# Second message layer rewritten as paired 64-row matmuls over two PSUM banks, with PSUM slots moved from the first-layer pool to the shared bank pool

A Trainium2 kernel in Tile, reviewed for correctness before it was run.

## The reference

~~~python
import numpy as np
import jax
import jax.numpy as jnp
def _softmax(x, axis=-1):
    return jax.nn.softmax(x, axis=axis)
def _gelu(x):
    return jax.nn.gelu(x, approximate=True)
def _silu(x):
    return jax.nn.silu(x)
def _sigmoid(x):
    return jax.nn.sigmoid(x)
def _layernorm(x, axis=-1, eps=1e-05):
    m = jnp.mean(x, axis=axis, keepdims=True)
    v = jnp.var(x, axis=axis, keepdims=True)
    return (x - m) / jnp.sqrt(v + eps)
def _scatter_add(tgt, idx, src, axis=0):
    return tgt.at[idx].add(src)
def _segment_sum(src, seg, n):
    return jax.ops.segment_sum(src, seg, n)
kernel_name = 'mk_gnn_resnorm_d1_gnn_r8_42d599'
def setup_inputs(seed: int=0):
    np.random.seed(seed)
    _w = jnp.asarray
    def _rec_inputs():
        import jax
        import jax.numpy as jnp
        _gk = jax.random.key(seed)
        x = -0.000202 + 1 * jax.random.normal(jax.random.fold_in(_gk, 1), (6250, 128), jnp.float32)
        src = jax.random.randint(jax.random.fold_in(_gk, 2), (100000,), 0, 6250, jnp.int32)
        dst = jnp.minimum((6250 * jax.random.uniform(jax.random.fold_in(_gk, 3), (100000,)) ** 2.0).astype(jnp.int32), 49999)
        _o = jnp.argsort(dst, stable=True)
        src = src[_o]
        dst = dst[_o]
        return (x, src, dst)
    x, src, dst = _rec_inputs()
    def _L0_gnn_setup():
        import jax, jax.numpy as jnp
        import numpy as np
        N_NODES = 6250
        N_EDGES = 100000
        NODE_DIM = 128
        HIDDEN = 256
        def _glorot(key, shape):
            fan_in, fan_out = (shape[0], shape[1])
            lim = np.sqrt(6.0 / (fan_in + fan_out)).astype(np.float32)
            return jax.random.uniform(key, shape, jnp.float32, -lim, lim)
        key = jax.random.key(seed)
        ks = jax.random.split(key, 12)
        node_features = jax.random.normal(ks[0], (N_NODES, NODE_DIM), jnp.float32)
        edge_index = jax.random.randint(ks[1], (2, N_EDGES), 0, N_NODES, jnp.int64)
        return {'node_features': node_features, 'edge_index': edge_index, 'Wm1': _glorot(ks[2], (2 * NODE_DIM, HIDDEN)), 'bm1': jnp.zeros((HIDDEN,), jnp.float32), 'Wm2': _glorot(ks[3], (HIDDEN, HIDDEN)), 'bm2': jnp.zeros((HIDDEN,), jnp.float32), 'Wm3': _glorot(ks[4], (HIDDEN, NODE_DIM)), 'bm3': jnp.zeros((NODE_DIM,), jnp.float32), 'Wn1': _glorot(ks[5], (2 * NODE_DIM, HIDDEN)), 'bn1': jnp.zeros((HIDDEN,), jnp.float32), 'Wn2': _glorot(ks[6], (HIDDEN, NODE_DIM)), 'bn2': jnp.zeros((NODE_DIM,), jnp.float32)}
    _L0_gnn_all = _L0_gnn_setup()
    _L0_gnn_in = {k: v for k, v in _L0_gnn_all.items() if k in ('Wm1', 'bm1', 'Wm2', 'bm2', 'Wm3', 'bm3', 'Wn1', 'bn1', 'Wn2', 'bn2')}
    del _L0_gnn_all
    return {'x': x, 'src': src, 'dst': dst, 'L0_gnn_Wm1': _L0_gnn_in['Wm1'], 'L0_gnn_bm1': _L0_gnn_in['bm1'], 'L0_gnn_Wm2': _L0_gnn_in['Wm2'], 'L0_gnn_bm2': _L0_gnn_in['bm2'], 'L0_gnn_Wm3': _L0_gnn_in['Wm3'], 'L0_gnn_bm3': _L0_gnn_in['bm3'], 'L0_gnn_Wn1': _L0_gnn_in['Wn1'], 'L0_gnn_bn1': _L0_gnn_in['bn1'], 'L0_gnn_Wn2': _L0_gnn_in['Wn2'], 'L0_gnn_bn2': _L0_gnn_in['bn2']}
def reference(x, src, dst, L0_gnn_Wm1, L0_gnn_bm1, L0_gnn_Wm2, L0_gnn_bm2, L0_gnn_Wm3, L0_gnn_bm3, L0_gnn_Wn1, L0_gnn_bn1, L0_gnn_Wn2, L0_gnn_bn2):
    import jax
    import jax.numpy as jnp
    def _L0_gnn_ref(node_features, edge_index, Wm1, bm1, Wm2, bm2, Wm3, bm3, Wn1, bn1, Wn2, bn2):
        import jax, jax.numpy as jnp
        import numpy as np
        N_NODES = 6250
        N_EDGES = 100000
        NODE_DIM = 128
        HIDDEN = 256
        def _glorot(key, shape):
            fan_in, fan_out = (shape[0], shape[1])
            lim = np.sqrt(6.0 / (fan_in + fan_out)).astype(np.float32)
            return jax.random.uniform(key, shape, jnp.float32, -lim, lim)
        num_nodes = node_features.shape[0]
        row, col = (edge_index[0], edge_index[1])
        msg_in = jnp.concatenate([node_features[row], node_features[col]], axis=-1)
        h = jax.nn.relu(msg_in @ Wm1 + bm1)
        h = jax.nn.relu(h @ Wm2 + bm2)
        messages = h @ Wm3 + bm3
        agg = jax.ops.segment_sum(messages, col, num_segments=num_nodes)
        count = jax.ops.segment_sum(jnp.ones((messages.shape[0],), messages.dtype), col, num_segments=num_nodes)
        agg = agg / jnp.clip(count, 1.0)[:, None]
        node_in = jnp.concatenate([node_features, agg], axis=-1)
        upd = jax.nn.relu(node_in @ Wn1 + bn1) @ Wn2 + bn2
        return node_features + upd
    edge_index = jnp.stack([src, dst])
    x = _layernorm(x + _L0_gnn_ref(x, edge_index, L0_gnn_Wm1, L0_gnn_bm1, L0_gnn_Wm2, L0_gnn_bm2, L0_gnn_Wm3, L0_gnn_bm3, L0_gnn_Wn1, L0_gnn_bn1, L0_gnn_Wn2, L0_gnn_bn2), axis=-1)
    return x
_drawn_inputs = setup_inputs
def setup_inputs(seed=0):
    import zlib
    import numpy as np
    out = dict(_drawn_inputs(seed))
    spreads = {'L0_gnn_bm1': (0.0, 0.79),
     'L0_gnn_bm2': (0.0, 0.382),
     'L0_gnn_bm3': (0.0, 0.382),
     'L0_gnn_bn1': (0.0, 0.1),
     'L0_gnn_bn2': (0.0, 0.1)}
    factors = {}
    for name, (base, spread) in spreads.items():
        noise = np.random.default_rng([zlib.crc32(name.encode()), seed]).standard_normal(out[name].shape)
        drawn = base * np.exp(spread * noise) if base else spread * noise
        out[name] = jnp.asarray(drawn.astype(out[name].dtype))
    for name, factor in factors.items():
        out[name] = (out[name] * factor).astype(out[name].dtype)
    return out
~~~

## The kernel before

This version passed the check below.

Parts that the change does not touch are left out, as marked.

~~~python
import math
from contextlib import ExitStack
import concourse.bass as bass
import concourse.tile as tile
from concourse import mybir
from concourse.bass import ds
from concourse.masks import make_identity
from concourse._compat import with_exitstack
F32 = mybir.dt.float32
BF16 = mybir.dt.bfloat16
I32 = mybir.dt.int32
AF = mybir.ActivationFunctionType
ALU = mybir.AluOpType
AX = mybir.AxisListType
ENG = mybir.EngineType
PSUM = bass.MemoryType.PSUM
DRAM = bass.MemoryType.DRAM
P = 128
EPS = 1e-5
NONE = 16384
WN = 32
WB = 21
LATE = 6
HALVES = 54 - LATE
PAIRS = 80 - LATE
XS = 1
B_FIRST = 4
B_EARLY = 8
B_FROM = 10
# ... lines 30 to 47 left out
):
    nc = tc.nc
    N, D = x.shape
    E = src.shape[0]
    H = wm1.shape[1]
    HC = H // P
    GT = 4
    GE = GT * P
    HE = 2 * P
    NG = -(-E // GE)
    NGF = E // GE
    LAST = E - NGF * GE
    LT = -(-LAST // P)
    NT = -(-N // P)
    NTF = N // P
    NPAD = NT * P
    NQ = 2 * WN
    R = NG // 2
# ... lines 66 to 70 left out
    NACC = N + WN
    LE = LATE * 2 * GE
    GL = NG - 2 * LATE
    assert (E - LE) % 16 == 0 and GL % 4 == 0
    REGIONS = ((0, PAIRS, 2), (PAIRS, R - LATE, 1), (R - LATE, R, 2))
# ... lines 76 to 80 left out
    const = ctx.enter_context(tc.tile_pool(name="const", bufs=1))
    dram = ctx.enter_context(tc.tile_pool(name="dram", bufs=1, space=DRAM))
    srcT = const.tile([P, NG, GT], I32, name="srcT")
    srcX = const.tile([P, 2 * XS, GT], I32, name="srcX")
    srcP = const.tile([P, 4, GT], I32, name="srcP")
    dloc = const.tile([P, NG, GT], F32, name="dloc")
    starts_i = const.tile([WN + 1, NG * GT], I32, name="starts_i")
    tilei, uniti = starts_i[0:1], starts_i[WN:WN + 1]
    morei = const.tile([1, NG], I32, name="morei")
    again_i = const.tile([1, 1], I32, name="again_i")
    RT = 2 * GT
    least = const.tile([R, RT], F32, name="least")
    ints = const.tile([R, RT + 2], I32, name="ints")
    x_sb = const.tile([P, NT, D], F32, name="x_sb")
    xT = const.tile([P, NT * P], F32, name="xT")
    acc = const.tile([P, HC + 1, NACC], F32, name="acc")
    atab = dram.tile([NT * P, H], F32, name="atab")
    btab = dram.tile([NPAD, 3, H], BF16, name="btab")
    reltab = dram.tile([2, NG, HE], BF16, name="reltab")
    dpad = dram.tile([NG * GE], I32, name="dpad")
    basetab = dram.tile([NG * GT], F32, name="basetab")
    idle = const.tile([P, HE], BF16, name="idle")
    nc.vector.memset(idle, 0.0)
    ident = const.tile([P, P], F32, name="ident")
    make_identity(nc, ident)
    iota_n = const.tile([P, 1, WN], F32, name="iota_n")
    nc.gpsimd.iota(iota_n, pattern=[[0, 1], [1, WN]], base=0, channel_multiplier=0,
                   allow_small_or_imprecise_dtypes=True)
    iota_b = const.tile([P, 1, WN], F32, name="iota_b")
    nc.vector.tensor_copy(iota_b, iota_n)
    nc.vector.memset(iota_b[:, :, WB:], 4.0 * NONE)
    row_i = const.tile([P, 1], I32, name="row_i")
    nc.gpsimd.iota(row_i, pattern=[[0, 1]], base=0, channel_multiplier=1)
    in_pairs = const.tile([R, 1], F32, name="in_pairs")
    in_halves = const.tile([R, 1], F32, name="in_halves")
    late = const.tile([R, 1], F32, name="late")
# ... lines 117 to 120 left out
    NB = 2 * P
# ... lines 122 to 127 left out
    ended = const.tile([R, 1], F32, name="ended")
    nc.vector.memset(ended, 0.0)
    made = const.tile([R, 1], F32, name="made")
    nc.vector.tensor_scalar(made, row_i[:R], float(P), float(-P - WB - 1), op0=ALU.mult, op1=ALU.add)
    nc.vector.tensor_scalar(made, made, float(B_FIRST * P - WB - 1), float(N - 1), op0=ALU.max, op1=ALU.min)
    p_i = const.tile([P, 1], I32, name="p_i")
# ... lines 134 to 137 left out
    iota_p = const.tile([P, 1], F32, name="iota_p")
    past = const.tile([P, 1], F32, name="past")
# ... lines 140 to 142 left out
    row_of = const.tile([P, 1], F32, name="row_of")
# ... lines 144 to 149 left out
    eps = const.tile([P, 1], F32, name="eps")
    nc.vector.memset(eps, EPS)
    zero = const.tile([P, 1], F32, name="zero")
# ... lines 153 to 160 left out
    w1 = const.tile([P, 2, H], F32, name="w1")
    w2 = const.tile([P, HC, H], F32, name="w2")
    w3 = const.tile([P, HC, D], F32, name="w3")
    b1 = const.tile([P, HC], F32, name="b1")
    b2 = const.tile([P, HC], F32, name="b2")
    nb2 = const.tile([P, 1, H], F32, name="nb2")
    b3 = const.tile([P, 1], F32, name="b3")
    b23 = const.tile([P, 1], F32, name="b23")
    bu1 = const.tile([P, HC], F32, name="bu1")
    wu1 = const.tile([P, 2, H], F32, name="wu1")
    wu2 = const.tile([P, HC, D], F32, name="wu2")
    bu2 = const.tile([P, 1, D], F32, name="bu2")
    x_flat = x_sb.rearrange("p t d -> p (t d)")
    NH = GT * (H + 1)
    h2s = [x_flat[:, k * NH:(k + 1) * NH].rearrange("p (j h) -> p j h", j=GT) for k in range(4)]
    SPARE = 4 * NH
# ... lines 177 to 189 left out
    AT = 2 * NACC
    dst_f = scratch(AT + 5 * 2 * GE, 2 * GE, R).rearrange("r (s e) -> r s e", s=2)
    BT = 2 * GE * (XS + 1)
# ... lines 193 to 227 left out
    ld = edge.enter_context(tc.tile_pool(name="ld", bufs=4, side="right"))
    halves = [slice(h * NQ, (h + 1) * NQ) for h in range(2)]
    def places(q):
        rb = ld.tile([P, 4, HE], BF16, name="places", bufs=2)
# ... lines 232 to 235 left out
    with tc.tile_pool(name="prep", bufs=1) as prep, tc.tile_pool(name="pp", bufs=3, space=PSUM) as pp, tc.tile_pool(
        name="pb", bufs=5, space=PSUM
    ) as pb:
        src_i, dst_i = (scratch(AT + k * 2 * GE, 2 * GE, R).bitcast(I32) for k in range(2))
# ... lines 240 to 242 left out
        HEAD = 2 * XS * GT
        src_h = prep.tile([HEAD, P], I32, name="src_h")
        src_hf = prep.tile([HEAD, P], F32, name="src_hf")
# ... lines 246 to 266 left out
        with nc.allow_non_contiguous_dma(reason="a bias, one value a partition"):
            nc.scalar.dma_start(b1, bm1.rearrange("(c p) -> p c", p=P))
        nc.sync.dma_start(nb2[:, 0, :], bm2.rearrange("(o h) -> o h", o=1).to_broadcast([P, H]))
        nc.sync.dma_start(w2, wm2.rearrange("(k p) h -> p k h", p=P))
        nc.vector.memset(xT[:, N:], 0.0)
        most = prep.tile([R, RT], F32, name="most")
        span_i = prep.tile([R, RT], I32, name="span_i")
        more = prep.tile([R, 2, RT], F32, name="more")
        offs = prep.tile([R, 2, RT], F32, name="offs")
        first_of = prep.tile([R, RT], F32, name="first_of")
        worst = prep.tile([R, 2, 2], F32, name="worst")
        def by_tile(ap):
            return ap.rearrange("r (k e) -> r k e", e=P)
        def index_work():
            nc.vector.tensor_reduce(least, by_tile(dst_i), AX.X, ALU.min)
            nc.vector.tensor_scalar(least, least, made, None, op0=ALU.min)
            yield
            nc.vector.scalar_tensor_tensor(real, dst_i, float(N), dst_i, op0=ALU.is_lt, op1=ALU.mult)
            yield
            nc.vector.tensor_reduce(most, by_tile(real), AX.X, ALU.max)
            yield
            nc.vector.tensor_tensor(most, most, least, op=ALU.max)
            nc.vector.tensor_sub(most, most, least)
            nc.vector.tensor_scalar(span_i, most, 5.0, 0.0, op0=ALU.subtract, op1=ALU.max)
            nc.vector.tensor_scalar(span_i, span_i, 4, None, op0=ALU.logical_shift_right)
            nc.vector.tensor_copy(more[:, 0], span_i)
            pair, unit = offs[:, 0], offs[:, 1]
            even = least.rearrange("r (k o) -> r k o", o=2)
            nc.vector.tensor_tensor(pair.rearrange("r (k o) -> r k o", o=2), even,
                                    even[:, :, :1].to_broadcast([R, GT, 2]), op=ALU.subtract)
            nc.vector.tensor_scalar(unit, pair, in_pairs, None, op0=ALU.mult)
            nc.vector.tensor_scalar(pair, pair, in_halves, None, op0=ALU.mult)
            nc.vector.tensor_sub(first_of, least, pair)
            yield
            nc.vector.tensor_tensor(by_tile(rel.bitcast(BF16)[:, :2 * GE]), by_tile(dst_i),
                                    first_of.rearrange("r (k o) -> r k o", o=1).to_broadcast([R, RT, P]),
                                    op=ALU.subtract)
            nc.sync.dma_start(reltab.rearrange("h (r s) e -> r s h e", s=2),
# ... lines 305 to 312 left out
            nc.vector.tensor_add(first_of, most, pair)
            nc.vector.scalar_tensor_tensor(over, over, float(WB - WN), first_of, op0=ALU.add, op1=ALU.max)
            nc.vector.tensor_scalar(over, over, float(WB - 1), None, op0=ALU.subtract)
            nc.vector.scalar_tensor_tensor(over, unit, -1.0, over, op0=ALU.mult, op1=ALU.max)
            nc.vector.scalar_tensor_tensor(over, pair, -1.0, over, op0=ALU.mult, op1=ALU.max)
            nc.vector.tensor_scalar(first_of, least, ended, -1.0, op0=ALU.subtract, op1=ALU.mult)
            nc.vector.tensor_tensor(over, over, first_of, op=ALU.max)
            nc.vector.scalar_tensor_tensor(first_of, most, 1.0 - WN, least, op0=ALU.add, op1=ALU.add)
            nc.vector.scalar_tensor_tensor(over, first_of, late, over, op0=ALU.mult, op1=ALU.max)
            nc.vector.tensor_reduce(worst, more.rearrange("r t (s j) -> r t s j", s=2), AX.X, ALU.max)
            nc.vector.tensor_scalar(worst[:, 1], worst[:, 1], 0.0, 1.0, op0=ALU.max, op1=ALU.min)
            nc.vector.tensor_copy(ints[:, :RT], least)
            nc.vector.scalar_tensor_tensor(ints[:, RT:], worst[:, 0], 1.0, worst[:, 1], op0=ALU.add, op1=ALU.mult)
            nc.vector.tensor_sub(unit, least, unit)
            nc.vector.scalar_tensor_tensor(unit.rearrange("r (s j) -> r s j", s=2),
                                           worst[:, 1].rearrange("r (s o) -> r s o", o=1).to_broadcast([R, 2, GT]),
                                           4.0 * NONE, unit.rearrange("r (s j) -> r s j", s=2),
                                           op0=ALU.mult, op1=ALU.add)
            yield
            nc.vector.tensor_tensor(by_tile(dst_f.rearrange("r s e -> r (s e)")), by_tile(dst_i),
                                    unit.rearrange("r (k o) -> r k o", o=1).to_broadcast([R, RT, P]),
                                    op=ALU.subtract)
        order = ExitStack()
# ... lines 336 to 338 left out
        BLOCKS = -(-NT // 4)
        a_rows = [scratch(NACC + k * GT * H, GT * H).rearrange("p (i h) -> p i h", i=GT) for k in range(NACC // (GT * H))]
        def heads():
            ph = pp.tile([P, HEAD], F32, name="ph", tag="pp")
            nc.tensor.transpose(ph, src_hf, ident[:HEAD, :HEAD])
            nc.vector.tensor_copy(srcX.rearrange("p g j -> p (g j)"), ph)
            for g in range(2 * XS):
                for j in range(GT):
                    nc.gpsimd.indirect_dma_start(
                        out=x_rows[g][:, j, :], out_offset=None, in_=x[:, :],
                        in_offset=bass.IndirectOffsetOnAxis(ap=srcX[:, g, j:j + 1], axis=0))
        def products(t0, m, k):
            pbt = pb.tile([P, 2, H], F32, name="pbt")
            for a in range(m):
                nc.tensor.matmul(pbt[:, a, :], xT[:, (t0 + a) * P:(t0 + a + 1) * P], w1[:, k, :],
                                 start=True, stop=True)
            return pbt
        def a_table(t0, copy, rows):
# ... lines 357 to 361 left out
        def turn(t0):
            m = min(4, NT - t0)
            pt = pp.tile([P, 4, P], F32, name="pt", tag="pp")
            for i in range(m):
                n = min(P, N - (t0 + i) * P)
                nc.tensor.transpose(pt[:, i, :n], x_sb[:n, t0 + i, :], ident[:n, :n])
            w = min(m * P, N - t0 * P)
            cut = 2 * P if t0 == 0 else w
# ... lines 370 to 372 left out
        def source_columns(s):
            ps = pp.tile([P, GT, R], F32, name="ps", tag="pp")
            for j in range(GT):
                nc.tensor.transpose(ps[:, j, :], src_f[:, s * GE + j * P:s * GE + (j + 1) * P], ident[:R, :R])
            nc.vector.tensor_copy(srcT.rearrange("p (r s) j -> p s j r", s=2)[:, s], ps)
        def x_turn(g):
            px, xt = pp.tile([P, GT * P], F32, name="px", tag="pp"), x_turned[g % 2]
            for j in range(GT):
                nc.tensor.transpose(px[:, j * P:(j + 1) * P], x_rows[g][:, j, :], ident)
            (nc.vector.tensor_copy if g % 2 else nc.scalar.copy)(xt, px)
            return xt
        busy = pp.tile([P, 2, HE], F32, name="busy", tag="pp")
        for k in range(14):
            nc.tensor.matmul(busy[:, k % 2], idle[:, :P], idle, start=True, stop=True)
        turn(0)
        heads()
        for k in range(4):
            nc.tensor.matmul(busy[:, k % 2], idle[:, :P], idle, start=True, stop=True)
        work = index_work()
        for i in range(BLOCKS):
            tiles = range(4 * i, min(4 * i + 4, NT), 2)
            rows = a_rows[i % len(a_rows)]
            for n, t0 in enumerate(tiles):
                if n == (i == 0) and i + 1 < BLOCKS:
                    turn(4 * i + 4)
                a_table(t0, nc.vector.tensor_copy if n else nc.scalar.copy, rows)
            for _ in range(0 if i < 1 else 1):
                next(work, None)
            a_store(4 * i, rows)
            if i == BLOCKS - 5:
                first_rows()
            if BLOCKS - 4 <= i < BLOCKS - 2:
                source_columns(i - BLOCKS + 4)
        for _ in work:
            pass
        assert XS == 1 and B_FIRST == 4 and B_EARLY == 8
        xts = {g: x_turn(g) for g in range(2 * XS)}
        nc.vector.tensor_scalar(nb2, nb2, -1.0, None, op0=ALU.mult)
        first_places = places(0)
        early = [(t0, products(t0, 2, 1), b_rows, rest) for t0, rest in zip(range(0, B_FIRST, 2), (b_rest, b_more))]
        for last in (False, True):
            for parts in early:
                b_term(*parts, last)
    def late_loads():
        nc.sync.dma_start(w3, wm3.rearrange("(k p) h -> p k h", p=P))
        nc.sync.dma_start(wu1, wn1.rearrange("(k p) h -> p k h", p=P))
        with nc.allow_non_contiguous_dma(reason="a bias, one value a partition"):
            nc.sync.dma_start(b2, bm2.rearrange("(c p) -> p c", p=P))
            nc.sync.dma_start(b3, bm3.rearrange("(c p) -> p c", p=P))
            nc.sync.dma_start(bu1, bn1.rearrange("(c p) -> p c", p=P))
        nc.sync.dma_start(wu2, wn2.rearrange("(k p) h -> p k h", p=P))
    with edge, tc.tile_pool(name="wk", bufs=2) as wk, tc.tile_pool(
        name="p1", bufs=2, space=PSUM
    ) as p1, tc.tile_pool(name="p2", bufs=4, space=PSUM) as p2:
        h2s.append(wk.tile([P, GT, H + 1], F32, name="h2_more", bufs=1))
        for t in h2s:
            nc.vector.memset(t[:, :, H:], 1.0)
        def bank():
            return p2.tile([P, 2, H], F32, name="bank")
        def flat_bank():
            return bank().rearrange("p t h -> p (t h)")
        def gather(idx):
            ag = ld.tile([P, GT, H], F32, name="rows")
            for j in range(GT):
                nc.gpsimd.indirect_dma_start(
                    out=ag[:, j, :], out_offset=None, in_=atab[:, :],
                    in_offset=bass.IndirectOffsetOnAxis(ap=idx[:, j:j + 1], axis=0))
            return ag
        def fetch(firsts, nk):
            bw = ld.tile([P, 2, H], BF16, name="terms", bufs=6)
            for j in range(0, len(firsts), 2 // nk):
                terms = btab[ds(firsts[j], WB + 1)].rearrange("n c h -> (n c) h")
                nc.sync.dma_start(bw[halves[j // 2], j % 2, :], terms[:NQ])
            return bw
        def hot_rows(rb):
            oht = wk.tile([P, 2, HE], BF16, name="oht")
            nc.vector.tensor_scalar(oht, rb, iota_p, None, op0=ALU.is_equal)
            return oht
        def hot_nodes(dl, ng, iota):
            oh = wk.tile([P, 2, GT, WN], F32, name="oh", bufs=6)
            nc.vector.tensor_tensor(oh[:, :ng].rearrange("p g j n -> p (g j) n"),
                                    iota.to_broadcast([P, ng * GT, WN]),
                                    dl.rearrange("p (j o) -> p j o", o=1).to_broadcast([P, ng * GT, WN]),
                                    op=ALU.is_equal)
            return oh
        def open_layer(ag, nt, xt=None):
            nh = nt // 2
            ph = p1.tile([P, 2, HC, HE], F32, name="ph")
            for c in range(HC):
                if xt is not None:
                    for h in range(nh):
                        nc.tensor.matmul(ph[:, h, c, :], w1[:, 0, c * P:(c + 1) * P], xt[:, h * HE:(h + 1) * HE],
                                         start=(c == 0), stop=False, skip_group_check=True)
                    continue
                for u in range(GT):
                    for h in range(nh):
                        nc.tensor.matmul(ph[:, h, c, u * NQ:(u + 1) * NQ], ag[halves[h], u, c * P:(c + 1) * P],
                                         ident[halves[h], halves[h]], is_transpose=True,
                                         start=(c == 0 and u == 0), stop=False, skip_group_check=True)
            return ph
        def first_layer(ag, bw, oht, nt, nk, ph=None):
            nh = nt // 2
            if ph is None:
                ph = open_layer(ag, nt)
            n = HE // nk
            for c in range(HC):
                for k in range(nk):
                    for h in range(nh):
                        nc.tensor.matmul(ph[:, h, c, k * n:(k + 1) * n], bw[halves[h], k, c * P:(c + 1) * P],
                                         oht[halves[h], k * n:(k + 1) * n], start=False, stop=True,
                                         skip_group_check=True)
            h1 = wk.tile([P, HC, GE], F32, name="h1", bufs=3)
            for c in range(HC):
                nc.scalar.activation(h1[:, c, :nh * HE].rearrange("p (h e) -> p h e", h=nh), ph[:, :nh, c, :],
                                     AF.Relu, bias=b1[:, c:c + 1])
            return h1
        def second_layer(h1, h2, nt):
            for j0 in range(0, nt, 2):
                ph2 = bank()
                for j in range(j0, j0 + 2):
                    for c in range(HC):
                        nc.tensor.matmul(ph2[:, j - j0, :], h1[:, c, j * P:(j + 1) * P],
                                         w2[:, c, :], start=(c == 0), stop=(c == HC - 1))
                nc.vector.tensor_tensor(h2[:, j0:j0 + 2, :H], ph2, nb2.to_broadcast([P, 2, H]), op=ALU.max)
        def sums(banks):
            pgs = []
            for windows in banks:
                pg = flat_bank()
                for t in range(max(map(len, windows))):
                    for w, tiles in enumerate(windows):
                        oh, h2 = tiles[t]
                        nc.tensor.matmul(pg[w * WN:(w + 1) * WN, :H + 1], oh, h2, start=(t == 0),
                                         stop=(t == len(tiles) - 1), skip_group_check=True)
                pgs.append(pg)
            return pgs
        def part_of(pgs, nts):
            part = wk.tile([P, 2, H + 1], F32, name="part", bufs=1)
            for i, (pg, nt) in enumerate(zip(pgs, nts)):
                nc.scalar.copy(part[:nt * WN, i], pg[:nt * WN, :H + 1])
            return part
        def turned(part, nts):
            pts = [flat_bank()[:, :2 * (HC + 1) * NQ].rearrange("p (g c q) -> p g c q", g=2, q=NQ) for _ in range(2)]
            for i, nt in enumerate(nts):
                for c in range(HC + 1):
                    for h in range(nt // 2):
                        rows = (part[halves[h], i, c * P:(c + 1) * P] if c < HC
                                else part[halves[h], i, H:].to_broadcast([NQ, P]))
                        nc.tensor.matmul(pts[h][:, i, c, :], rows, ident[halves[h], halves[h]], is_transpose=True,
                                         start=True, stop=True, skip_group_check=True)
            return pts
        def add_up(pts, firsts, nts):
# ... lines 524 to 529 left out
        def load_bases(ap, n, engine):
            _, firsts = nc.values_load_multi_w_load_instructions(
                ap[:, :n], engines=(engine,), min_val=0, max_val=N - 1,
                skip_runtime_bounds_check_because="the least of a window's destinations, or that "
                "and further windows, held to the nodes")
            return list(firsts)
        NP = NG // 2
        NTS = [LT if g == GL - 1 else GT for g in range(NG)]
# ... lines 538 to 545 left out
        def units_of(g):
            q, n = g // 2, wide_of[g]
            tiles = [(ohs[q][:, g % 2, j, :], h2s[g % len(h2s)][:, j, :]) for j in range(NTS[g])]
            return [tiles[j:j + n] for j in range(0, NTS[g], n)]
        PIECE = -(-NACC // 8)
        clears = [acc[:, c, k * PIECE:min((k + 1) * PIECE, NACC)] for c in reversed(range(HC + 1)) for k in range(8)]
        def clear(n):
            for k in range(n):
                if k % 2:
                    nc.scalar.copy(clears[0], zero.to_broadcast(list(clears[0].shape)))
                else:
                    nc.vector.memset(clears[0], 0.0)
# ... lines 558 to 577 left out
        def node_stage(k, apart):
            n0, n1 = pieces[k]
            w, n, r = shape_of(k)
            xr = wk.tile([P, 2, D], F32, name="xr")
# ... lines 582 to 588 left out
            for c in range(HC):
                nc.tensor.matmul(pmt[:, :w], w3[:, c, :], acc[:, c, n0:n1], start=(c == 0), stop=(c == HC - 1))
            by_i = agg.rearrange("p (i n) -> p i n", i=n)
            nc.vector.scalar_tensor_tensor(by_i, strided(acc[:, HC, n0:n1], k), b23, strided(pmt[:, :w], k),
                                           op0=ALU.mult, op1=ALU.add)
            nc.vector.tensor_mul(by_i, by_i, strided(rc, k))
            yield
            nc.vector.scalar_tensor_tensor(xr[:r, :n], xr[:r, :n], 2.0, bu2[:r].to_broadcast([r, n, D]),
                                           op0=ALU.mult, op1=ALU.add)
            put = bank()
            for c in range(HC):
                here = put[:, c, :w]
                if n == 2:
                    here = here.rearrange("p (i n j) -> p i j n", i=2, j=2)
                elif n1 != N:
                    here = here.rearrange("p (n q) -> p q n", q=4)
                nc.tensor.matmul(here, wu1[:, 0, c * P:(c + 1) * P], x_of(k), start=(c == 0), stop=False,
                                 skip_group_check=True)
            u = node_part(k, 2, 2).rearrange("p (c n) -> p c n", c=HC)
            for c in range(HC):
                nc.tensor.matmul(put[:, c, :w], wu1[:, 1, c * P:(c + 1) * P], agg, start=False, stop=True,
                                 skip_group_check=True)
            for c in range(HC):
                nc.scalar.activation(u[:, c, :w], put[:, c, :w], AF.Relu, bias=bu1[:, c:c + 1])
            yield
            pot = flat_bank().rearrange("p (i d) -> p i d", d=D)
            for i in range(n):
                for c in range(HC):
                    nc.tensor.matmul(pot[:r, i, :], u[:, c, i * r:(i + 1) * r], wu2[:, c, :],
                                     start=(i == 0 and c == 0), stop=(c == HC - 1), skip_group_check=True)
            y = wk.tile([P, 2, D], F32, name="y")
            nc.vector.tensor_add(y[:r, :n], xr[:r, :n], pot[:r, :n])
            stats = wk.tile([P, 2, 6], F32, name="stats")
            mv = wk.tile([P, 2, 2], F32, name="mv")
# ... lines 623 to 625 left out
            sd = wk.tile([P, 2], F32, name="sd")
# ... lines 627 to 629 left out
            rs = wk.tile([P, 2], F32, name="rs")
            nc.vector.reciprocal(rs[:r, :n], sd[:r, :n])
            sh = wk.tile([P, 2], F32, name="sh")
# ... lines 633 to 637 left out
        def sources(g):
            return srcP[:, g % 4, :] if g == 4 or (g > 4 and g % 2) else srcT[:, g, :]
        def pace(g):
            return srcP[:, g % 4, :], srcT[:, g, :]
# ... lines 642 to 648 left out
        B_STEPS = B_FROM + 2 * (NT - B_EARLY) + 2
        added = {g: at + (2 if at < NG else 1) for at, gs in jobs.items() for k in gs for g in k}
        begins, step = {}, B_STEPS
        for k, r in enumerate(due):
            step = max(step, max(added[g] for g in range(min(2 * r, NG))))
            begins[step] = k
            step += 2
        assert max(begins) < NG + 7
        nodes, terms, rows = [], {}, {}
        def turn_sums(turning):
            if turning:
                part, gs, nws = turning
                firsts = [load_bases(uniti[0:1, unit_at[k]:unit_at[k] + n], n, ENG.DVE) for k, n in zip(gs, nws)]
                add_up(turned(part, nws), firsts, nws)
        def late_weights():
            late_loads()
            none = wk.tile([16, (NG * GE - E) // 16], I32, name="none", bufs=1)
            nc.vector.memset(none, NONE)
            for to, rows in ((dpad[E - LE:GL * GE], none), (dpad[:E - LE], dst[LE:]), (dpad[GL * GE:], dst[:LE])):
                nc.sync.dma_start(to.rearrange("(p e) -> p e", p=16),
                                  rows if rows is none else rows.rearrange("(p e) -> p e", p=16))
            nc.sync.dma_start(bu2[:, 0, :], bn2.rearrange("(o h) -> o h", o=1).to_broadcast([P, D]))
        def made_weights():
            most_more = wk.tile([1, 1], F32, name="most_more", bufs=1)
            nc.vector.tensor_reduce(most_more, morei, AX.X, ALU.max)
            nc.vector.tensor_scalar(again_i, most_more, 1.0, None, op0=ALU.min)
            pb3 = bank().rearrange("p t h -> p (t h)")[:, :1]
            for c in range(HC):
                nc.tensor.matmul(pb3, w3[:, c, :], b2[:, c:c + 1], start=(c == 0), stop=(c == HC - 1))
            nc.vector.tensor_add(b23, b3, pb3)
        turning = None
        rels[0] = first_places
        def first_step():
            for k in xts:
                xts[k] = open_layer(None, NTS[k], xts[k])
            ohts[0] = hot_rows(rels[0][:, :2])
            for h in range(2):
                pd = flat_bank()[:, :GT * R].rearrange("p (j r) -> p j r", j=GT)
                for j in range(GT):
                    nc.tensor.transpose(pd[:, j, :], dst_f[:, h, j * P:(j + 1) * P], ident[:R, :R])
                nc.scalar.copy(dloc.rearrange("p (r s) j -> p s j r", s=2)[:, h], pd)
            early = []
            for t0, rest in zip(range(B_FIRST, B_EARLY, 2), (b_more, b_last)):
                pbt = bank()
                for a in range(2):
                    nc.tensor.matmul(pbt[:, a, :], xT[:, (t0 + a) * P:(t0 + a + 1) * P], w1[:, 1, :],
                                     start=True, stop=True)
                early.append((t0, pbt, b_next, rest))
            for last in (False, True):
                for parts in early:
                    b_term(*parts, last)
            busy = bank()
            for k in range(24):
                nc.tensor.matmul(busy[:, k % 2], idle[:, :P], idle, start=True, stop=True)
            make_nodes(0)
        for g in range(-4, NG + 14, 2):
            for i in range(g + 4, min(g + 6, NG)):
                terms[i] = fetch(load_bases(tilei[0:1, i * GT:(i + 1) * GT], NTS[i], ENG.SP), nk_of(i))
            if g < -2:
                continue
            if (g + 2) % 4 == 0 and g + 6 < NG:
                rels[(g + 6) // 4] = places((g + 6) // 4)
            if g < 0:
                continue
            turning = turn_sums(turning)
            if g == 0:
                first_step()
            for k in (g, g + 1):
                if k < NG:
                    s = st[k] = {}
                    s["h1"] = first_layer(rows.pop(k, None), terms.pop(k), ohts[k // 2][:, k % 2], NTS[k], nk_of(k),
                                          xts.pop(k, None))
                    if k == 2:
                        nc.scalar.copy(*pace(5))
                if 2 * XS <= k + 2 < NG:
                    rows[k + 2] = gather(sources(k + 2))
                if k % 2 == 0 and k + 2 < NG:
                    make_hot(k // 2 + 1)
                if k > NG:
                    turning = turn_sums(turning)
                if k < NG and 0 <= k - 1 < NG:
                    second_layer(st.pop(k - 1)["h1"], h2s[(k - 1) % len(h2s)], NTS[k - 1])
                if k in jobs:
                    gs = jobs.pop(k)
                    units_now = [[w for i in ks for w in units_of(i)] for ks in gs]
                    nws = [len(u) for u in units_now]
                    turning = part_of(sums(units_now), nws), [ks[0] for ks in gs], nws
                if k >= NG and 0 <= k - 1 < NG:
                    second_layer(st.pop(k - 1)["h1"], h2s[(k - 1) % len(h2s)], NTS[k - 1])
                if k % 2 == 0 and 2 <= k and k + 5 < NG:
                    nc.vector.tensor_copy(*pace(k + 5))
                if k == 1:
# ... lines 741 to 748 left out
            t0 = B_EARLY + (g - B_FROM) // 2
            if g >= B_FROM and (g - B_FROM) % 4 == 0 and t0 < NT:
                pbt = bank()
                for a in range(min(2, NT - t0)):
                    nc.tensor.matmul(pbt[:, a, :], xT[:, (t0 + a) * P:(t0 + a + 1) * P], w1[:, 1, :],
                                     start=True, stop=True)
                b_terms(t0, pbt, b_rows, b_rest)
            if g == 18:
# ... lines 757 to 759 left out
            if g == NG + 2:
                with tc.high_priority():
                    again = nc.values_load(
                        again_i[0:1, 0:1], min_val=0, max_val=1,
                        skip_runtime_bounds_check_because="0 or 1, by its computation")
        assert not st and not jobs and not turning and not clears and not xts and not terms and not rows
        assert not nodes
        turns.close()
        order.close()
        dpad_row = dpad.rearrange("(o e) -> o e", o=1)
        with tc.If(again > 0, preferred_fallthrough_block=True, label="again"):
            with tc.For_i(0, NG, 1) as g:
# ... lines 772 to 774 left out
                dcol = wk.tile([P, GT], I32, name="dcol", bufs=1)
                bcol = wk.tile([P, GT], F32, name="bcol", bufs=1)
                dl = wk.tile([P, GT], F32, name="dl", bufs=1)
                db = wk.tile([P, HE], I32, name="db", bufs=1)
                with nc.allow_non_contiguous_dma(reason="a destination a partition"):
                    nc.sync.dma_start(dcol, dpad[ds(g * GE, GE)].rearrange("(j p) -> p j", p=P))
                for h, half in enumerate(halves):
                    nc.sync.dma_start(db[half], dpad_row[:, ds(g * GE + h * HE, HE)].to_broadcast([NQ, HE]))
                nc.sync.dma_start(bcol, basetab.rearrange("(o t) -> o t", o=1)[:, ds(g * GT, GT)].to_broadcast([P, GT]))
                nc.vector.tensor_sub(dl, dcol, bcol)
                with tc.For_i(0, more, 1):
                    idx = wk.tile([P, GT], I32, name="idx")
                    nc.vector.tensor_copy(idx, srcT[:, ds(g, 1), :].rearrange("p o j -> p (o j)"))
                    pbc = wk.tile([P, 2], F32, name="pbc")
                    for h, half in enumerate(halves):
                        nc.vector.tensor_scalar(pbc[half], bcol[half, 2 * h:2 * h + 2], iota_p[half], None, op0=ALU.add)
                    ti = wk.tile([1, GT], I32, name="ti")
                    nc.vector.tensor_scalar_min(ti, tilei[0:1, ds(g * GT, GT)], float(N - 1))
                    ag, bw = gather(idx), fetch(load_bases(ti, GT, ENG.SP), 2)
                    oht = wk.tile([P, 2, HE], BF16, name="oht")
                    for k in range(2):
                        nc.vector.tensor_scalar(oht[:, 0, k * P:(k + 1) * P], db[:, k * P:(k + 1) * P], pbc[:, k:k + 1],
                                                None, op0=ALU.is_equal)
                    oh = hot_nodes(dl, 1, iota_b)
                    h1 = first_layer(ag, bw, oht[:, 0], GT, 2)
                    second_layer(h1, h2s[0], GT)
                    part = part_of(sums([[[(oh[:, 0, j, :], h2s[0][:, j, :])] for j in range(GT)]]), [GT])
                    add_up(turned(part, [GT]), [load_bases(ti, GT, ENG.DVE)], [GT])
                    for t, by in ((tilei[0:1, ds(g * GT, GT)], float(WB)), (bcol, float(WB)), (dl, -float(WB))):
                        nc.vector.tensor_scalar(t, t, by, None, op0=ALU.add)
            for k in range(len(pieces)):
                for _ in node_stage(k, False):
                    pass
_INS = ['x', 'src', 'dst', 'L0_gnn_Wm1', 'L0_gnn_bm1', 'L0_gnn_Wm2', 'L0_gnn_bm2', 'L0_gnn_Wm3',
        'L0_gnn_bm3', 'L0_gnn_Wn1', 'L0_gnn_bn1', 'L0_gnn_Wn2', 'L0_gnn_bn2']
_OUTS = [((6250, 128), 'float32')]
def kernel(**inputs):
    import numpy as _np
    import concourse.bacc as _bacc
    import concourse.tile as _tile
    from concourse import mybir as _mybir
    from concourse.bass_utils import run_bass_kernel_spmd as _run
    nc = _bacc.Bacc("TRN2", target_bir_lowering=False, num_devices=1)
    arrays, args = {}, []
    for name in _INS:
        a = _np.ascontiguousarray(inputs[name])
        arrays[f"in_{name}_dram"] = a
        args.append(nc.dram_tensor(f"in_{name}_dram", a.shape, _mybir.dt.from_np(a.dtype), kind="ExternalInput").ap())
    for i, (shape, dtype) in enumerate(_OUTS):
        dt = _mybir.dt.from_np(_np.dtype(dtype))
        args.append(nc.dram_tensor(f"out_{i}_dram", shape, dt, kind="ExternalOutput").ap())
    with _tile.TileContext(nc) as tc:
        kernel_body(tc, *args)
    r = _run(nc, [arrays], core_ids=[0])
# ... lines 829 to 831 left out
~~~

## The change

The second layer's 128-deep contractions are split into partition halves, so that two matmuls can run side by side in different row groups of the tensor array and hide each other's weight loads. Each pair issued together targets two different PSUM banks through `i = h ^ s`, and every output tile collects both halves over the two values of `s`. The shared bank pool grows to six slots to feed this. The first-layer pool drops to one slot, so the opening of group 1 moves from `first_step` to trip `k == 1`.

~~~diff
--- before.py
+++ after.py
@@ -421,10 +421,10 @@
             nc.sync.dma_start(b3, bm3.rearrange("(c p) -> p c", p=P))
             nc.sync.dma_start(bu1, bn1.rearrange("(c p) -> p c", p=P))
         nc.sync.dma_start(wu2, wn2.rearrange("(k p) h -> p k h", p=P))
     with edge, tc.tile_pool(name="wk", bufs=2) as wk, tc.tile_pool(
-        name="p1", bufs=2, space=PSUM
-    ) as p1, tc.tile_pool(name="p2", bufs=4, space=PSUM) as p2:
+        name="p1", bufs=1, space=PSUM
+    ) as p1, tc.tile_pool(name="p2", bufs=6, space=PSUM) as p2:
         h2s.append(wk.tile([P, GT, H + 1], F32, name="h2_more", bufs=1))
         for t in h2s:
             nc.vector.memset(t[:, :, H:], 1.0)
         def bank():
@@ -486,15 +486,22 @@
                 nc.scalar.activation(h1[:, c, :nh * HE].rearrange("p (h e) -> p h e", h=nh), ph[:, :nh, c, :],
                                      AF.Relu, bias=b1[:, c:c + 1])
             return h1
         def second_layer(h1, h2, nt):
-            for j0 in range(0, nt, 2):
-                ph2 = bank()
-                for j in range(j0, j0 + 2):
+            n = nt // 2
+            outs = [bank() for _ in halves]
+            for a in range(n):
+                for s in range(2):
                     for c in range(HC):
-                        nc.tensor.matmul(ph2[:, j - j0, :], h1[:, c, j * P:(j + 1) * P],
-                                         w2[:, c, :], start=(c == 0), stop=(c == HC - 1))
-                nc.vector.tensor_tensor(h2[:, j0:j0 + 2, :H], ph2, nb2.to_broadcast([P, 2, H]), op=ALU.max)
+                        for h, half in enumerate(halves):
+                            i = h ^ s
+                            j = i * n + a
+                            nc.tensor.matmul(outs[i][:, a, :], h1[half, c, j * P:(j + 1) * P], w2[half, c, :],
+                                             start=(a == 0 and s == 0 and c == 0), stop=(s == 1 and c == HC - 1),
+                                             skip_group_check=True)
+            for i, ph2 in enumerate(outs):
+                nc.vector.tensor_tensor(h2[:, i * n:(i + 1) * n, :H], ph2[:, :n], nb2.to_broadcast([P, n, H]),
+                                        op=ALU.max)
         def sums(banks):
             pgs = []
             for windows in banks:
                 pg = flat_bank()
@@ -678,10 +685,9 @@
             nc.vector.tensor_add(b23, b3, pb3)
         turning = None
         rels[0] = first_places
         def first_step():
-            for k in xts:
-                xts[k] = open_layer(None, NTS[k], xts[k])
+            xts[0] = open_layer(None, NTS[0], xts[0])
             ohts[0] = hot_rows(rels[0][:, :2])
             for h in range(2):
                 pd = flat_bank()[:, :GT * R].rearrange("p (j r) -> p j r", j=GT)
                 for j in range(GT):
@@ -715,8 +721,10 @@
                 first_step()
             for k in (g, g + 1):
                 if k < NG:
                     s = st[k] = {}
+                    if k == 1:
+                        xts[1] = open_layer(None, NTS[1], xts[1])
                     s["h1"] = first_layer(rows.pop(k, None), terms.pop(k), ohts[k // 2][:, k % 2], NTS[k], nk_of(k),
                                           xts.pop(k, None))
                     if k == 2:
                         nc.scalar.copy(*pace(5))
~~~

## The check

The check is the build for the chip, then a run in the instruction-level simulator with its race detector on. The run must end, and the outputs must be finite and agree with the reference within bounds. The ways it can end:

A. it passes
B. a data race: two accesses to the same memory (SBUF, PSUM or DRAM) that nothing orders, a PSUM bank conflict among them
C. a semaphore race: a wait that different increments can meet, or an increment or clear that is not ordered with a wait and can change what the wait sees
D. deadlock or hang: instructions wait on each other for ever, whether the build finds the cycle, the simulator stops, or the run times out
E. NaN or inf turns up in an output or on the way
F. wrong values: finite, but they differ from the reference by more than the check allows
G. a read of memory that was never written or still holds another tile's data, or an access out of bounds
H. the build refuses the kernel: no space, an operand or instruction that the hardware rules do not allow, or a check of the builder such as low-precision accumulation
I. the chip stops the program with an error

## The review, before the run

**PSUM space.** `ph` is [128, 2, 2, 256] fp32, or 4 KiB, which is two banks. `bank` is one bank. The total was 2·2 + 4 and is now 1·2 + 6, so it is still eight banks.

**Slots.** With one `ph` slot, the old `for k in xts` loop would have held two open tiles at once. The change opens only `xts[0]` in `first_step`. It opens `xts[1]` just before `first_layer` for k = 1, after group 0's ReLUs have read their tile. Later groups open and drain inside one call, so no cycle appears. Two `bank` tiles per `second_layer`, up to two in `sums`, two in `turned` and the node-stage tiles now draw on six slots rather than four.

**The delayed read of `x_turned[1]`.** It is now read after the rest of `first_step`. `BT = 2 * GE * (XS + 1)` is 2048, exactly the size of two gathered and two turned blocks, so the other scratch appears to begin after them. `clears` starts with the highest `c`. The exact layout lies in omitted lines, which leaves a small risk.

**Indices.** For nt = 4, n = 2: bank 0 holds tiles 0 and 1, bank 1 holds tiles 2 and 3, matching `h2[:, i * n:(i + 1) * n, :H]`. For the short group (LAST = 160, LT = 2), n = 1: each bank holds one tile and only `ph2[:, :n]` is read. Each tile gets 2 chunks × 2 halves = 4 products, with no term lost or doubled.

**Written-bits.** The first matmul into each bank is a = 0, s = 0, c = 0, with `start` true for both banks. It clears the whole bank over all four quadrants. The a = 1 columns therefore overwrite first and then add. This is sound, and `pot` already relies on the same rule.

**Operands.** fp32 slices at partitions 0 and 64 already appear in `open_layer` and `turned`, there as transposes. Column-tiled fp32 matmuls already appear in `sums`. A refusal is unlikely.

**Numerics.** Only the order of fp32 additions changes.

**Row tiles sharing a bank.** This place deserves the least trust. Issue order for one `a` is:

1. (s0,c0,h0) → bank 0, rows 0–63
2. (s0,c0,h1) → bank 1, rows 64–127
3. (s0,c1,h0) → bank 0, rows 0–63
4. (s0,c1,h1) → bank 1, rows 64–127
5. (s1,c0,h0) → bank 1, rows 0–63
6. (s1,c0,h1) → bank 0, rows 64–127
7. (s1,c1,h0) → bank 1, rows 0–63
8. (s1,c1,h1) → bank 0, rows 64–127

Within each pair the banks differ, but 4 and 5 are neighbours in different row tiles on the same bank, quadrants and columns. Matmul 5 needs only its own row group, which 3 frees a few nanoseconds before 4 ends. Matmul 8 and the first matmul of a = 1 meet the same way on bank 0. That is three handovers per full group and one for the short group, about 586 over 196 groups.

The Trainium skill's PSUM page says different row tiles may not write one bank at the same time. It reports a collision error from four fp32 columns up, and software must provide the ordering. These matmuls write 256 columns. Program order fixes start and finish order but does not stop overlap. No full-array matmul or cross-engine dependency stands between 4 and 5.

The older code never does this. `ph[:, h, ...]` and `pts[h]` tie each row half to its own bank for the tile's whole life.

What stays open is whether the race detector treats row tiles of one engine as concurrent, or whether Tile adds a wait here. If it takes PE program order as enough, everything else checks out and the version passes.

Chances: A 0.42, B 0.45, C 0.01, D 0.03, E 0.01, F 0.03, G 0.01, H 0.03, I 0.01.

Forecast: B

## The result

The version failed with a data race.

~~~text
PsumBankConflict: PSUM bank conflict (core 0): PE WRITE(bank_724) and the earlier PE WRITE(bank_724) both use PSUM bank 2, partitions 0-31, and nothing orders them: the earlier instruction is PE instruction #243 and engine PE is only synchronized with PE instructions through #227. PSUM collision: two Tensor Engine matmuls from different row tiles (stationary operands at SBUF partitions 64 and 0, tiling mode 64x128) write the same PSUM bank quadrant (partitions 0-127 and 0-127) without ordering. The PE array runs different row tiles of one tiling mode concurrently; on trn2 this is NRT error 1004 (PSUM_COLLISION) at 4 or more fp32 columns per matmul and silently wrong sums at 1-2 columns. Order the two with a semaphore wait, or put them on different banks. (neuron-cc's scheduler fences such pairs, in a pass concourse does not run; Tile serializes the accesses to each PSUM bank.)
Prior Instruction I-728 :  PE Matmult out=[dt.float32@bank_724_set:[[512, 128], [1, 256]]] in=[dt.float32@w2_147_set+33024:[[512, 64], [1, 256]], dt.float32@h1_678_set+66304:[[1024, 64], [1, 128]]] start_tensor_calc=False stop_tensor_calc=False tile_size=(64, 128) tile_position=(64, 0) 
Current Instruction I-729 :  PE Matmult out=[dt.float32@bank_724_set:[[512, 128], [1, 256]]] in=[dt.float32@w2_147_set:[[512, 64], [1, 256]], dt.float32@h1_678_set+256:[[1024, 64], [1, 128]]] start_tensor_calc=False stop_tensor_calc=False tile_size=(64, 128) tile_position=(0, 0) 
~~~

## The repair

A later version passed the same check. Against the failing version:

~~~diff
--- before.py
+++ after.py
@@ -418,18 +418,19 @@
         nc.sync.dma_start(wu1, wn1.rearrange("(k p) h -> p k h", p=P))
         with nc.allow_non_contiguous_dma(reason="a bias, one value a partition"):
             nc.sync.dma_start(b2, bm2.rearrange("(c p) -> p c", p=P))
             nc.sync.dma_start(b3, bm3.rearrange("(c p) -> p c", p=P))
             nc.sync.dma_start(bu1, bn1.rearrange("(c p) -> p c", p=P))
         nc.sync.dma_start(wu2, wn2.rearrange("(k p) h -> p k h", p=P))
     with edge, tc.tile_pool(name="wk", bufs=2) as wk, tc.tile_pool(
         name="p1", bufs=1, space=PSUM
     ) as p1, tc.tile_pool(name="p2", bufs=6, space=PSUM) as p2:
+        seen = wk.tile([1, 1], F32, name="seen", bufs=1)
         h2s.append(wk.tile([P, GT, H + 1], F32, name="h2_more", bufs=1))
         for t in h2s:
             nc.vector.memset(t[:, :, H:], 1.0)
         def bank():
             return p2.tile([P, 2, H], F32, name="bank")
         def flat_bank():
             return bank().rearrange("p t h -> p (t h)")
         def gather(idx):
             ag = ld.tile([P, GT, H], F32, name="rows")
@@ -480,33 +481,41 @@
                     for h in range(nh):
                         nc.tensor.matmul(ph[:, h, c, k * n:(k + 1) * n], bw[halves[h], k, c * P:(c + 1) * P],
                                          oht[halves[h], k * n:(k + 1) * n], start=False, stop=True,
                                          skip_group_check=True)
             h1 = wk.tile([P, HC, GE], F32, name="h1", bufs=3)
             for c in range(HC):
                 nc.scalar.activation(h1[:, c, :nh * HE].rearrange("p (h e) -> p h e", h=nh), ph[:, :nh, c, :],
                                      AF.Relu, bias=b1[:, c:c + 1])
             return h1
-        def second_layer(h1, h2, nt):
+        def row_halves(outs, h1, n, swap):
+            for a in range(n):
+                for c in range(HC):
+                    for h, half in enumerate(halves):
+                        i = h ^ swap
+                        j = i * n + a
+                        yield nc.tensor.matmul(outs[i][:, a, :], h1[half, c, j * P:(j + 1) * P], w2[half, c, :],
+                                               start=(not swap and a == 0 and c == 0),
+                                               stop=(swap == 1 and c == HC - 1), skip_group_check=True)
+        def second_begun(h1, nt):
+            outs = [bank() for _ in halves]
+            list(row_halves(outs, h1, nt // 2, 0))
+            nc.scalar.copy(seen, outs[1][:1, 0, :1])
+            return h1, outs
+        def second_ended(begun, h2, nt):
+            h1, outs = begun
             n = nt // 2
-            outs = [bank() for _ in halves]
-            for a in range(n):
-                for s in range(2):
-                    for c in range(HC):
-                        for h, half in enumerate(halves):
-                            i = h ^ s
-                            j = i * n + a
-                            nc.tensor.matmul(outs[i][:, a, :], h1[half, c, j * P:(j + 1) * P], w2[half, c, :],
-                                             start=(a == 0 and s == 0 and c == 0), stop=(s == 1 and c == HC - 1),
-                                             skip_group_check=True)
+            list(row_halves(outs, h1, n, 1))
             for i, ph2 in enumerate(outs):
                 nc.vector.tensor_tensor(h2[:, i * n:(i + 1) * n, :H], ph2[:, :n], nb2.to_broadcast([P, n, H]),
                                         op=ALU.max)
+        def second_layer(h1, h2, nt):
+            second_ended(second_begun(h1, nt), h2, nt)
         def sums(banks):
             pgs = []
             for windows in banks:
                 pg = flat_bank()
                 for t in range(max(map(len, windows))):
                     for w, tiles in enumerate(windows):
                         oh, h2 = tiles[t]
                         nc.tensor.matmul(pg[w * WN:(w + 1) * WN, :H + 1], oh, h2, start=(t == 0),
                                          stop=(t == len(tiles) - 1), skip_group_check=True)
@@ -728,20 +737,25 @@
                                           xts.pop(k, None))
                     if k == 2:
                         nc.scalar.copy(*pace(5))
                 if 2 * XS <= k + 2 < NG:
                     rows[k + 2] = gather(sources(k + 2))
                 if k % 2 == 0 and k + 2 < NG:
                     make_hot(k // 2 + 1)
                 if k > NG:
                     turning = turn_sums(turning)
-                if k < NG and 0 <= k - 1 < NG:
-                    second_layer(st.pop(k - 1)["h1"], h2s[(k - 1) % len(h2s)], NTS[k - 1])
+                if k < NG:
+                    for i in (k - 2, k - 1):
+                        s = st.get(i, {})
+                        if "begun" not in s and i == k - 1 >= 0:
+                            s["begun"] = second_begun(s["h1"], NTS[i])
+                        if "begun" in s and (i == k - 2 or k == NG - 1):
+                            second_ended(st.pop(i)["begun"], h2s[i % len(h2s)], NTS[i])
                 if k in jobs:
                     gs = jobs.pop(k)
                     units_now = [[w for i in ks for w in units_of(i)] for ks in gs]
                     nws = [len(u) for u in units_now]
                     turning = part_of(sums(units_now), nws), [ks[0] for ks in gs], nws
                 if k >= NG and 0 <= k - 1 < NG:
                     second_layer(st.pop(k - 1)["h1"], h2s[(k - 1) % len(h2s)], NTS[k - 1])
                 if k % 2 == 0 and 2 <= k and k + 5 < NG:
                     nc.vector.tensor_copy(*pace(k + 5))
~~~

## Which parts matter

Each of these was run through the same check:

- only the part of the repair at lines 427 to 427 (from `h2s.append(wk.tile([P, GT, H + 1], F32, name="h2_more", bufs=1))`) of the failing version: failed with a data race, as before
- the repair without its part at lines 737 to 738 (from `if k < NG and 0 <= k - 1 < NG:`) of the failing version: passed the check

## Why

**The fault.** The changed `second_layer` lets both row halves write one PSUM bank with no wait between them. The lines are `for s in range(2):`, `i = h ^ s` and the matmul into `outs[i][:, a, :]` with stationary rows `h1[half, ...]`. For `s` = 0 the lower half writes bank 0 of the pair and the upper half writes bank 1. For `s` = 1 they swap, and nothing is placed at the swap.

**The message, decoded.** A partition row of `w2` is 512 elements, and a row of `h1` is 1024.

- Earlier instruction: `w2_147_set+33024` is 64·512 + 256, so partition 64 and c = 1. `h1_678_set+66304` is 64·1024 + 512 + 256, so partition 64, c = 1, j = 2.
- Current instruction: `w2_147_set` at offset 0 is partition 0 and c = 0. `h1_678_set+256` is partition 0, c = 0, j = 2.

Both write columns 0–255 of `bank_724_set`. Tile j = 2 with a = 0 means i = 1 and n = 2, so this is a full group and the bank is `outs[1]`. The earlier instruction is (s = 0, c = 1, h = 1) and the current one is (s = 1, c = 0, h = 0). They are the fourth and fifth matmuls of a = 0, the first place in a call where one bank passes from one row half to the other.

The tool says the PE is synchronized with its own instructions only through #227, while the earlier write is #243. Program order on one engine is not accepted as an order between row tiles of one tiling mode that write the same PSUM bank quadrant.

**What the repair does.** `row_halves` takes `swap` as an argument, so all products of one swap value come first. During that phase each row half keeps its own bank. `second_begun` then runs `nc.scalar.copy(seen, outs[1][:1, 0, :1])`, and `second_ended` issues the swapped products.

The ScalarE copy must wait for the PE writes to `outs[1]`. It reads one element of the a = 0 columns; that it also waits for the a = 1 products rests on dependencies being kept by bank, and the pass is consistent with that. The first swapped product (h = 0, i = 1) writes the same bank, so it must wait for the copy. The last unswapped write to `outs[0]` comes just before the last one to `outs[1]` in PE order, so one round trip covers both banks. This is a real completion wait and cures the fault. The Trainium skill's PSUM page allows a synchronised read of a partial sum inside an accumulation group. The value in `seen` is not used in the printed code; only the dependency matters.

**What decides which lines matter.** The part at line 427 alone, the allocation of `seen`, failed as before: an allocated tile that nothing uses orders nothing. The repair without the part at lines 737–738 passed. Spreading begin and end over two trips is therefore not needed to pass the check; it leaves other work between the two phases. The cure is the rewrite of `second_layer` together with the tile that its copy writes. The pool sizes and the delayed opening of group 1 are unchanged by the repair and have nothing to do with the fault.

**Not settled.** The phase split and the copy were not tried apart. By the message's rule the split alone would leave one unordered handover on each of the two banks, and one copy in the old order would leave the later swaps unordered; both not run. Nor is it shown why no wait was generated here, although the message says that Tile serializes accesses to each bank. Any speed effect is not shown.

## On a chip

Yes, it can do harm: the Trainium skill's PSUM page reports, as measured on trn2, that two TensorE writes from different row tiles of one tiling mode into one bank and quadrant raise error 1004 from four fp32 columns per matmul, and these write 256. That this exact pair overlaps in time on a chip is not shown by any run here.

## The review in hindsight

The review forecast B and named the right pair. The deciding step was writing out the eight matmuls with bank and row range, and seeing that "4 and 5 are neighbours in different row tiles on the same bank, quadrants and columns". The operand offsets in the tool's message decode to exactly those two.

It also separated start and finish order from absence of overlap: "Program order fixes start and finish order but does not stop overlap." The comparison with `ph[:, h, ...]` and `pts[h]`, which give each row half its own bank, showed why the earlier version passed.

The tally of "three handovers per full group" is right for neighbours and counts no other pairs. By the message's measure, any unsynchronized pair on one bank from opposite halves conflicts, so matmuls 3 and 6 on bank 0 would count too (not run). This did not affect the forecast. It rightly left open whether a wait would be generated; the run showed none between this pair.

## What to carry to other kernels

When a contraction is split into row halves that run side by side, write down for every matmul its row range and its PSUM bank. If a bank passes from one row half to another, look for a completion wait at that point; program order on the PE is not one. Two shapes to look for are one bank per half for the whole phase, or products grouped so that each bank is handed over once, with a real dependency through another engine there; check that it waits for the last write to every bank that is handed over. A tile that is allocated but not used orders nothing.
